# A change to a kernel

A Trainium2 kernel in raw Bass. Each change is traced through the code before it is run; then its result is given, and at the end why.

## The inputs

The reference program's inputs, by name, type and shape:

~~~text
L0_attn_x: float32 [16, 256, 128]
L0_attn_W_in: float32 [128, 512]
L0_attn_conv_w: float32 [4, 1, 256]
L0_attn_conv_b: float32 [256]
L0_attn_W_x: float32 [256, 96]
L0_attn_W_dt: float32 [64, 256]
L0_attn_b_dt: float32 [256]
L0_attn_A_log: float32 [256, 16]
L0_attn_D: float32 [256]
L0_attn_W_out: float32 [256, 128]
L0_ffn_gate_w: float32 [128, 64]
L0_ffn_gate_b: float32 [64]
L0_ffn_w1: float32 [64, 128, 512]
L0_ffn_b1: float32 [64, 512]
L0_ffn_w2: float32 [64, 512, 128]
L0_ffn_b2: float32 [64, 128]
~~~

## The kernel

This version passes the check below. Parts that the changes do not touch are left out, as marked.

~~~python
import concourse.bass as bass
from concourse import mybir
from contextlib import ExitStack
FP = mybir.dt.float32
BF = mybir.dt.bfloat16
HF = mybir.dt.float16
I32 = mybir.dt.int32
U32 = mybir.dt.uint32
ALU = mybir.AluOpType
ACT = mybir.ActivationFunctionType
P = 128
T = 4096
D = 128
NI = T // P
E = 64
CAP = 64
H = 512
HC = H // P
K = 3
PAIRS = E // 2
RING = 8
ROUNDS = PAIRS // RING
BS, SEQ = 16, 256
C2 = 2
NS = 16
DTR = 64
KC = 4
CH = 512
NQ = T // CH
EPS = 1e-5
SLOTS = 4
GS = NS // SLOTS
CW = P // SLOTS
NCG = C2 * P // CW
STEPS = 2 * NCG
RP = 7
PIECES = [(0, 4), (4, 8), (8, 16), (16, 24), (24, 32)]
OUT_PIECES = [(0, 8), (8, 16), (16, 24), (24, 28), (28, 32)]
PIECE = [next(q for q, (i0, i1) in enumerate(PIECES) if i0 <= 4 * g < i1) for g in range(8)]
class Sems:
    def __init__(self, ctx, nc, prefix):
        self._c, self._nc, self._p, self._d = ctx, nc, prefix, {}
    def again(self, use, totals):
        return Use(self, use, totals)
    def __call__(self, name):
        if name not in self._d:
            self._d[name] = self._c.enter_context(self._nc.semaphore(f"{self._p}_{name}"))
        return self._d[name]
class Use:
    def __init__(self, sems, use, totals):
        self._s, self._u, self._t = sems, use, totals
    def __call__(self, name):
        return self._s(name)
    def at(self, name, value):
        return self._s(name), self._u * self._t[name] + value
STAT_TOTALS = dict(stats=NI, meanvar=NI, rstd=6, root=1)
NEWTON = 13
LN_TOTALS = dict(normed=24, normed_act=8, transposed=8, xT=8)
MOE_TOTALS = dict(logits=5, m8=NI, ix8=NI, ixf=1, mdiff=1, gexp=1, gs=3, V=K, marks=2, mask=2, before=1, running=1,
# ... lines 60 to 62 left out
def macaron(nc, x_in, W_in, conv_w, conv_b, W_x, W_dt, b_dt, A_log, D_w, W_out,
            gate_w, gate_b, w1, b1, w2, b2, out):
    ctx = ExitStack()
    with ctx:
        def sb(name, shape, dt=FP):
            return ctx.enter_context(nc.sbuf_tensor(name, shape, dt))
        xn_dram = [nc.dram_tensor(f"xn_dram{f}", [T, D], FP).ap() for f in range(2)]
        y_dram = [nc.dram_tensor(f"y_dram{f}", [K * T, D], FP).ap() for f in range(2)]
        c_dram = nc.dram_tensor("c_dram", [NQ, NS, CH], FP).ap()
        dt_dram = nc.dram_tensor("dt_dram", [NQ, C2, P, CH], FP).ap()
        b2_dram = nc.dram_tensor("b2_dram", [3, E, D], BF).ap()
        X = sb("X", [P, NI, D])
        R1 = sb("R1", [P, 4096])
        R2 = sb("R2", [P, 4096])
        BIG = sb("BIG", [P, 32768])
# ... lines 78 to 92 left out
        BT = sb("BT", [P, 4, NS])
# ... lines 94 to 103 left out
        earlier = sb("earlier", [P, P], BF)
# ... lines 105 to 123 left out
        XN = R1[:, :].rearrange("p (i d) -> p i d", d=D)
        XT = R2[:, :]
# ... lines 126 to 130 left out
        V = R2[:, 0:3072].bitcast(BF).rearrange("p (k e i) -> p k e i", k=K, i=NI)
# ... lines 132 to 135 left out
        W = BIG[:, B0 + 2048:B0 + 5120].bitcast(HF).rearrange("p (k e i) -> p k e i", k=K, i=NI)
# ... lines 137 to 155 left out
        YK = BIG[:, 0:K * 4096].rearrange("p (k i d) -> p k i d", k=K, d=D)
# ... lines 157 to 160 left out
        HH = [BIG[:, 24576 + 1024 * u:25600 + 1024 * u].rearrange("p (h t) -> p h t", h=C2) for u in range(3)]
        SG = [BIG[:, 27648 + 1024 * u:28672 + 1024 * u].rearrange("p (h t) -> p h t", h=C2) for u in range(2)]
# ... lines 163 to 168 left out
        DT, DTU = [state_more[:, u, :].rearrange("p (h t) -> p h t", h=C2) for u in range(2)]
        dT = [small[:, 1024 * u:1024 * u + 1024].rearrange("p (k c) -> p k c", k=4) for u in range(2)]
        ps = ctx.enter_context(nc.psum_tensor("ps", [P, 8, 512], FP))
        L = ps[:, 0:5, :].rearrange("p g (k e) -> p (g k) e", e=E)[:, 4:4 + NI]
        G = Sems(ctx, nc, "g")
        M = Sems(ctx, nc, "m")
        moe_sems, ln_sems = Sems(ctx, nc, "e"), Sems(ctx, nc, "l")
        MST = M.again(0, STAT_TOTALS)
        F = [moe_sems.again(n, MOE_TOTALS) for n in range(2)]
        LNS = [ln_sems.again(n, LN_TOTALS) for n in range(2)]
        LST = [ln_sems.again(n, STAT_TOTALS) for n in range(2)]
# ... lines 180 to 182 left out
        def inverse_root(e, S, i0, i1, n):
            def step(instruction):
                nonlocal n
                n += 1
                instruction.then_inc(S("rstd"), 1)
                e.wait_ge(*S.at("rstd", n))
# ... lines 189 to 192 left out
            for k in range(3):
                step(nc.vector.tensor_tensor(y, r, r, ALU.mult))
                step(nc.vector.scalar_tensor_tensor(out=z, in0=y, scalar=-0.5, in1=v, op0=ALU.mult, op1=ALU.mult))
                step(nc.vector.scalar_tensor_tensor(out=r, in0=z, scalar=1.5, in1=r, op0=ALU.add, op1=ALU.mult))
            step(nc.vector.scalar_tensor_tensor(out=nmr[:, i0:i1], in0=mv[:, i0:i1, 0], scalar=-1.0, in1=r,
                                                op0=ALU.mult, op1=ALU.mult))
        def root_vector(e, S, i0, i1, n, m):
            def step(instruction):
                nonlocal n
                n += 1
                instruction.then_inc(S("rstd"), 1)
                e.wait_ge(*S.at("rstd", n))
# ... lines 205 to 207 left out
            step(nc.vector.reciprocal(r, z))
            step(nc.vector.tensor_tensor(y, r, r, ALU.mult))
            step(nc.vector.scalar_tensor_tensor(out=z, in0=y, scalar=-0.5, in1=v, op0=ALU.mult, op1=ALU.mult))
            step(nc.vector.scalar_tensor_tensor(out=r, in0=z, scalar=1.5, in1=r, op0=ALU.add, op1=ALU.mult))
            step(nc.vector.scalar_tensor_tensor(out=nmr[:, i0:i1], in0=mv[:, i0:i1, 0], scalar=-1.0, in1=r,
                                                op0=ALU.mult, op1=ALU.mult))
        def root_scalar(e, S, i0, i1, n):
            e.wait_ge(*S.at("rstd", n + 1))
            nc.scalar.activation(rs[:, 2, i0:i1], rs[:, 0, i0:i1], ACT.Sqrt).then_inc(S("root"), 1)
        def ln_stats(e, S, g0, g1, before_stats=None):
            for g in range(g0, g1 + 1):
                for i in range(4 * g, 4 * g + 4) if g < g1 else ():
                    if before_stats:
                        before_stats(i)
                    nc.vector.bn_stats(st[:, i, :], X[:, i, :]).then_inc(S("stats"), 1)
                for i in range(4 * g - 4, 4 * g) if g > g0 else ():
                    e.wait_ge(*S.at("stats", i + 1))
                    nc.vector.bn_aggr(mv[:, i, :], st[:, i, :]).then_inc(S("meanvar"), 1)
        def ln_vector(e, S, g0, before_stats=None):
            ln_stats(e, S, g0, 8, before_stats)
            e.wait_ge(*S.at("meanvar", NI))
            root_vector(e, S, 0, NI, 0, 0)
        def ln_normalise(e, S):
            for i in range(NI):
                if i % 4 < 3:
                    nc.vector.tensor_scalar(XN[:, i, :], X[:, i, :], mv[:, i, 0:1], rstd[:, i:i + 1],
                                            ALU.subtract, ALU.mult).then_inc(S("normed"), 1)
        def ln_scalar(e, S, ST):
            root_scalar(e, ST, 0, NI, 0)
            e.wait_ge(*ST.at("rstd", STAT_TOTALS["rstd"]))
            for i in range(3, NI, 4):
                nc.scalar.activation(XN[:, i, :], X[:, i, :], ACT.Identity, bias=nmr[:, i:i + 1],
                                     scale=rstd[:, i:i + 1]).then_inc(S("normed_act"), 1)
        def ln_transpose(e, S, g):
            e.wait_ge(*S.at("normed", 3 * g + 3))
            e.wait_ge(*S.at("normed_act", g + 1))
            if g >= 3:
                e.wait_ge(*S.at("xT", g - 2))
            for k in range(4):
                last = nc.tensor.transpose(ps[:, 5 + g % 3, k * P:(k + 1) * P], XN[:, 4 * g + k, :], ident[:, :])
            last.then_inc(S("transposed"), 1)
        def ln_copy(e, S, g):
            e.wait_ge(*S.at("transposed", g + 1))
            src = ps[:, 5 + g % 3, :].rearrange("d (k p) -> d k p", k=4)
            dst = XT.rearrange("d (i p) -> d i p", i=NI)[:, 4 * g:4 * g + 4, :]
            nc.scalar.activation(dst, src, ACT.Copy).then_inc(S("xT"), 1)
        EARLY = (2, 3)
        def weights(name, f, r, s):
            if type(r) is int and r == ROUNDS - 1 and s in EARLY:
                b = RING + EARLY.index(s)
                return b, G(f"{name}_{b}"), 16 * (f + 1)
            loads = ROUNDS - (s in EARLY)
            return s, G(f"{name}_{s}"), 16 * (loads * f + r + 1) + (16 * (ROUNDS * f + r + 1) if name == "w2" else 0)
        def moe_sync(e, S, f):
            def load_w1(r, s):
                b, loaded, _ = weights("w1", f, r, s)
                e.dma_start(w1s[b], w1v[bass.ds(RING * r + s, 1)].rearrange("o d a h -> (o d) a h"))\
                    .then_inc(loaded, 16)
            def load_w2(r, s):
                b, loaded, _ = weights("w2", f, r, s)
                e.dma_start(wbuf[b][:, 1024:2048].rearrange("p (a h) -> p a h", a=2),
                            w2v[bass.ds(RING * r + s, 1)].rearrange("o p a h -> (o p) a h")).then_inc(loaded, 16)
            def load_b2(r, s):
                e.dma_start(b2s[s], b2v[bass.ds(RING * r + s, 1)].rearrange("o w a d -> (o w) a d")).then_inc(G(f"w2_{s}"), 16)
            def reload_w1(j, s, r):
                if not (type(r) is int and r == ROUNDS - 1 and s in EARLY):
                    e.wait_ge(*S.at("h_psum", j - RING + 1))
                    load_w1(r, s)
            def reload_w2(j, s, r):
                e.wait_ge(*S.at("y_psum", j - RING + 1))
                load_b2(r, s)
                if not (type(r) is int and r == ROUNDS - 1 and s in EARLY):
                    load_w2(r, s)
# ... lines 281 to 294 left out
            for k in range(K):
                e.dma_start(y_dram[f][k * T:(k + 1) * T, :].rearrange("(p i) d -> p i d", p=P),
                            zeros[:, :].unsqueeze(1).broadcast_to([P, 32, 128])).then_inc(S("zeroed"), 16)
            for s in range(2):
                reload_w1(RING + s, s, 1)
# ... lines 300 to 307 left out
        def moe_scalar(e, S, LS, f, between=None):
# ... lines 309 to 315 left out
            def xt_copy(j, s, r):
                e.wait_ge(*S.at("x_psum", j + 1))
                if not (type(j) is int and j < 2):
                    e.wait_ge(*S.at("h_psum", j - 1))
                nc.scalar.activation(xt[s % 2], ps[:, 7 * (s % 2), 0:P], ACT.Copy).then_inc(S("xt"), 1)
            def gelu(j, s, r):
                e.wait_ge(*S.at("hb", j + 1))
                if not (type(j) is int and j < 2):
                    e.wait_ge(*S.at("y_psum", j - 1))
                nc.scalar.activation(hT[s % 2].rearrange("p c n -> p (c n)"), hb[s % 2], ACT.Gelu)\
                    .then_inc(S("hT"), 1)
            def gate_diagonals(j, s, r):
                if f == 1 and s % 4 == 3:
                    return
                for k in range(K):
                    nc.scalar.activation(gdiag[k][:, bass.ds(P * j, P)], ident[:, :], ACT.Copy,
                                         scale=gate[:, bass.ds(j, 1), k]).then_inc(S("gdiag"), 1)
# ... lines 333 to 338 left out
        def pipeline(e, ring, rounds, stages, start=0):
            def one(r):
                for s in range(ring):
                    for lead, do in stages:
                        j, slot, rr = ring * r + s + lead, (s + lead) % ring, r + (s + lead) // ring
                        if type(r) is int and not 0 <= j < ring * rounds:
                            continue
                        do(j, slot, rr)
            one(start)
            with e.Fori(start + 1, rounds - 1) as r:
                one(r)
            one(rounds - 1)
        def moe_tensor(e, S, LS, f, between=None):
            def tiles(g):
                return range(max(0, 8 * g - 4), min(NI, 8 * g + 4))
            def logits(g):
                e.wait_ge(*LS.at("xT", min(8, 2 * g + 1)))
                for i in tiles(g):
                    last = nc.tensor.matmul(L[:, i, :], XT[:, i * P:i * P + P], gw[:, :],
                                            start=False, stop=(i == tiles(g)[-1]))
                last.then_inc(S("logits"), 1)
            def keep_clock(bank, count):
                for _ in range(count):
                    nc.tensor.matmul(ps[:, bank, :], ones[:, :], ones[:, :].unsqueeze(1).broadcast_to([P, 4, P]),
                                     start=True, stop=True)
            if f == 0:
                e.wait_ge(G("ones"), 3)
                keep_clock(5, 10)
                e.wait_ge(G("gwb"), 32)
            else:
                e.wait_ge(M("scanned"), STEPS * NQ)
                e.wait_ge(M("y"), 2 * NQ)
            for g in range(5):
                n = len(tiles(g))
                nc.tensor.matmul(L[:, tiles(g)[0]:tiles(g)[0] + n, :], one[:, :],
                                 gb[:, :].unsqueeze(1).broadcast_to([1, n, E]), start=True, stop=False)
            keep_clock(5, 6 if f == 0 else 12)
            if f == 1:
                e.wait_ge(M("x"), NQ)
# ... lines 378 to 419 left out
            def later(j):
                return not (type(j) is int and j < 2)
            def t_in(j, s, r):
                e.wait_ge(G(f"gathered{s}"), 16 * (ROUNDS * f + r + 1))
                if later(j):
                    e.wait_ge(*S.at("xt", j - 1))
                nc.tensor.transpose(ps[:, 7 * (s % 2), 0:P], xg[s], ident[:, :]).then_inc(S("x_psum"), 1)
            def mm1(j, s, r):
                e.wait_ge(*S.at("xt", j + 1))
                b, loaded, count = weights("w1", f, r, s)
                e.wait_ge(loaded, count)
                if later(j):
                    e.wait_ge(*S.at("hs", j - 1))
                for a in range(2):
                    last = nc.tensor.matmul(ps[a * CAP:(a + 1) * CAP, 1 + s % 2, :], xt[s % 2][:, a * CAP:(a + 1) * CAP],
                                            w1s[b][:, a, :], start=True, stop=True)
                last.then_inc(S("h_psum"), 1)
            def ht(j, s, r):
                e.wait_ge(*S.at("hs", j + 1))
                if later(j):
                    e.wait_ge(*S.at("hb", j - 1))
                for c in range(HC):
                    last = nc.tensor.transpose(ps[:, 3 + s % 2, c * P:(c + 1) * P],
                                               hs[s % 2].rearrange("n (p c) -> n c p", c=HC)[:, c, :], ident[:, :])
                last.then_inc(S("ht_psum"), 1)
# ... lines 445 to 471 left out
        def gate_sums(e, S, f, g, part=None):
            tiles = 4 if f == 0 else 3
            if g == 0:
                e.wait_ge(*S.at("gdiag", K * (NI if f == 0 else NI // 4 * 3)))
                e.wait_ge(*S.at("yo", PAIRS))
            e.wait_ge(G(f"yk{PIECE[g]}"), 16 * K * (f + 1))
            if g >= 4:
                e.wait_ge(*S.at("x", g - 3))
            for i in (0, 1, 2, 3)[2 * part if part else 0:tiles if part != 0 else 2]:
                for k in range(K):
                    last = nc.tensor.matmul(ps[:, g % 4, i * P:(i + 1) * P],
# ... lines 483 to 486 left out
        def moe_vector(e, S, LS, f, before_stats=None):
            ln_vector(e, LST[f], 0 if f == 0 else 3, before_stats)
            ln_normalise(e, LS)
            for g in range(6):
                for i in range(max(0, 8 * g - 12), min(NI, 8 * g - 4)):
                    e.wait_ge(*S.at("m8", i + 1))
                    nc.vector.max_index(ix8[:, i, :], m8[:, i, :], L[:, i, :]).then_inc(S("ix8"), 1)
                for i in range(max(0, 8 * g - 4), min(NI, 8 * g + 4)):
                    e.wait_ge(*S.at("logits", g + 1))
                    nc.vector.max(m8[:, i, :], L[:, i, :]).then_inc(S("m8"), 1)
            e.wait_ge(*S.at("ix8", NI))
            nc.vector.tensor_copy(ixb[:, :, :].rearrange("p k (j q) -> p j q k", j=4),
                                  ix8[:, :, 0:K].rearrange("p (q j) k -> p j q k", j=4)).then_inc(S("ixf"), 1)
            nc.vector.tensor_tensor(gate[:, :, :], m8[:, :, 0:K], m8[:, :, 0:1].broadcast_to([P, NI, K]),
                                    ALU.subtract).then_inc(S("mdiff"), 1)
            e.wait_ge(*S.at("ixf", 1))
            e.wait_ge(G("code"), 3 + f)
            for k in range(K):
                nc.vector.tensor_tensor(V[:, k], iotaE, ixb[:, k, :].unsqueeze(1).broadcast_to([P, E, NI]),
                                        ALU.is_equal).then_inc(S("V"), 1)
            for k in range(1, K):
                e.wait_ge(*S.at("V", k + 1))
                if k > 1:
                    e.wait_ge(*S.at("marks", k - 1))
                nc.vector.tensor_tensor(marks, V[:, 0] if k == 1 else marks, V[:, k], ALU.add)\
                    .then_inc(S("marks"), 1)
            for k in range(K):
                nc.vector.tensor_tensor(W[:, k], V[:, k], number[:, :].unsqueeze(1).broadcast_to([P, E, NI]),
                                        ALU.mult).then_inc(S("W"), 1)
            e.wait_ge(*S.at("before", 1))
            e.wait_ge(*S.at("mask", 2))
            nc.vector.tensor_tensor_scan(running.rearrange("p e q -> p (e q)"), mask.rearrange("p e q -> p (e q)"),
                                         ps[:, 7, :], 0.0, ALU.mult, ALU.add).then_inc(S("running"), 1)
            e.wait_ge(*S.at("running", 1))
            prefix_j = prefix.rearrange("p e (j q) -> p j e q", j=4)
# ... lines 522 to 528 left out
            e.wait_ge(*S.at("prefix", 4))
            nc.vector.tensor_tensor(picked, V, prefix.unsqueeze(1).broadcast_to([P, K, E, NI]), ALU.mult)\
                .then_inc(S("picked"), 1)
            half = E // 2
# ... lines 533 to 538 left out
            for k in range(K):
                nc.vector.tensor_tensor(place[k], iotaE, picked[:, k, 0:1, :].broadcast_to([P, CAP, NI]),
                                        ALU.is_equal).then_inc(S("place"), 1)
            e.wait_ge(*S.at("gexp", 1))
# ... lines 543 to 546 left out
            nc.vector.scalar_tensor_tensor(out=gate[:, :, :], in0=gate[:, :, :], scalar=0.5,
                                           in1=gsum[:, :].unsqueeze(2).broadcast_to([P, NI, K]),
                                           op0=ALU.mult, op1=ALU.mult).then_inc(S("gs"), 1)
            sums = ps[:, 6, 0:K * E].rearrange("p (k e) -> p k e", k=K)
            e.wait_ge(*S.at("halves", 1))
            e.wait_ge(G("later_by"), 2 * K)
            nc.vector.scalar_tensor_tensor(out=codes, in0=sums, scalar=0.0, in1=later_by[:, :, :],
                                           op0=ALU.is_gt, op1=ALU.mult).then_inc(S("gathered_codes"), 1)
            e.wait_ge(*S.at("gathered_codes", 1))
            nc.vector.tensor_tensor(codes, sums, codes, ALU.add).then_inc(S("gathered_codes"), 1)
# ... lines 557 to 569 left out
            nc.vector.tensor_tensor(tok_idx[:, :], part[:, 0, :], part[:, 1, :], ALU.add).then_inc(S("decode"), 1)
            nc.vector.tensor_scalar(empty, whole, 0.0, float(2 * K * T), ALU.is_equal, ALU.mult).then_inc(S("decode"), 1)
            nc.vector.tensor_scalar(ci[:, :], ci[:, :], 12, 12, ALU.arith_shift_right, ALU.logical_shift_left)\
                .then_inc(S("decode"), 1)
# ... lines 574 to 577 left out
            def later(j):
                return not (type(j) is int and j < 2)
            def h_copy(j, s, r):
                e.wait_ge(*S.at("h_psum", j + 1))
                if later(j):
                    e.wait_ge(*S.at("ht_psum", j - 1))
                nc.vector.tensor_copy(hs[s % 2], ps[:, 1 + s % 2, :]).then_inc(S("hs"), 1)
            def bias1(j, s, r):
                e.wait_ge(*S.at("ht_psum", j + 1))
                if later(j):
                    e.wait_ge(*S.at("hT", j - 1))
                bias = b1T[:, bass.ds(2 * HC * j, 2 * HC)].unsqueeze(2).broadcast_to([P, 2 * HC, CAP])
                nc.vector.tensor_tensor(hb[s % 2].rearrange("p (c n) -> p c n", n=CAP),
                                        ps[:, 3 + s % 2, :].rearrange("p (c n) -> p c n", n=CAP), bias,
                                        ALU.add).then_inc(S("hb"), 1)
            def y_copy(j, s, r):
                e.wait_ge(*S.at("y_psum", j + 1))
                if f or not (type(r) is int and r == 0):
                    e.wait_ge(G(f"scattered{s}"), 16 * (ROUNDS * f + r))
                nc.vector.tensor_copy(yo[s], ps[:, 5 + s % 2, 0:D]).then_inc(S("yo"), 1)
# ... lines 598 to 601 left out
        def moe_sum(e, S, g):
            e.wait_ge(*S.at("sum", g + 1))
            t = X[:, 4 * g:4 * g + 4, :].rearrange("p i d -> p (i d)")
            nc.vector.tensor_tensor(t, t, ps[:, g % 4, :], ALU.add).then_inc(S("x"), 1)
        def moe_residual(e, S, f, g):
            i = 4 * g + 3
            e.wait_ge(G(f"yk{PIECE[g]}"), 16 * K * (f + 1))
            for k in range(K):
                if k:
                    e.wait_ge(*S.at("x4", K * g + k))
                nc.vector.scalar_tensor_tensor(out=X[:, i, :], in0=YK[:, k, i, :], scalar=gate[:, i, k:k + 1],
                                               in1=X[:, i, :], op0=ALU.mult, op1=ALU.add).then_inc(S("x4"), 1)
                if k == 0:
                    e.wait_ge(*S.at("sum", g + 1))
                    t = X[:, 4 * g:4 * g + 3, :].rearrange("p i d -> p (i d)")
                    nc.vector.tensor_tensor(t, t, ps[:, g % 4, 0:3 * D], ALU.add).then_inc(S("x"), 1)
# ... lines 618 to 627 left out
            def gather(j):
                s = j % RING
                if j >= RING:
                    e.wait_ge(*S.at("x_psum", j - RING + 1))
                nc.gpsimd.indirect_dma_start(
                    xg[s], None, xn_dram[f], bass.IndirectOffsetOnAxis(tok_idx[:, j:j + 1].bitcast(U32), 0),
                    bounds_check=T - 1, oob_is_err=False).then_inc(G(f"gathered{s}"), 16)
# ... lines 635 to 646 left out
        def wait(e, name, value):
            if value > 0:
                e.wait_ge(M(name), value)
        def place_of(n):
            return n // 8, n // 4 % 2, n % 4
        def mamba_sync(e):
            def load_rows(b, h):
                wait(e, f"dt_stored{h}", 16 * (b + 1))
                wait(e, "dA", STEPS * (b - 1) + 8 * h + 8)
                for slot in range(SLOTS):
                    e.dma_start(dtR[h][CW * slot:CW * slot + CW], dt_dram[b, h].rearrange("(j c) t -> c j t", j=SLOTS))\
                        .then_inc(M(f"dt_rows{h}"), 16)
            for b in range(-1, NQ):
                if b >= 0:
# ... lines 661 to 666 left out
                    for slot in range(SLOTS):
                        e.dma_start(Cf[b % 2][CW * slot:CW * slot + CW].rearrange("p g b t -> p (g b t)"),
                                    c_dram[b].rearrange("(s g) t -> s (g t)", s=SLOTS)[slot].unsqueeze(0)
                                    .broadcast_to([CW, GS * CH])).then_inc(M("c_loaded"), 16)
                    if b > 0:
                        load_rows(b, 0)
                    load_rows(b, 1)
                f = b + 1
                if f < NQ:
                    wait(e, "bc", f + 1)
                    for bb in range(2):
                        e.dma_start(c_dram[f].rearrange("n (b k s) -> n b k s", k=4, b=2)[:, bb],
                                    bc[NS:2 * NS, :].rearrange("n (k b s) -> n b k s", k=4, b=2)[:, bb])\
                            .then_inc(M("c_stored"), 16)
                    for h in range(C2):
                        wait(e, "dt", 2 * f + h + 1)
                        e.dma_start(dt_dram[f, h], DT[:, h, :]).then_inc(M(f"dt_stored{h}"), 16)
        def t_bank(f):
            return 7 if f == 1 else 6
        def raw_bank(f, h):
            return 5 - h if f == 1 else 6 - h
        def x_bank(b):
            return 4 + b if b < 2 else 7
        def mamba_tensor(e):
            def transposes(f):
                wait(e, "xn", f + 1)
                if f != 1:
                    wait(e, "gate", 2 * f - 2)
                for j in range(4):
                    last = nc.tensor.transpose(ps[:, t_bank(f), j * P:j * P + P], XNc[:, j, :], ident[:, :])
                last.then_inc(M("t_psum"), 1)
            def raw(f, h):
                if h == 0:
                    wait(e, "XT", f + 1)
                else:
                    wait(e, "y", 2 * f - 4)
                    if f == 1:
                        wait(e, "BT", 1)
                nc.tensor.matmul(ps[:, raw_bank(f, h), :], Wr[:, h * P:h * P + P], XTp[f % 2][:, :, KC - 1:KC - 1 + SEQ],
                                 start=True, stop=True).then_inc(M("raw_psum"), 1)
            def gates(b, h):
                wait(e, "dt", min(2 * NQ, 2 * b + 3 + h))
                nc.tensor.matmul(ps[:, 6 + h, :], Wg[:, h * P:h * P + P], XTp[b % 2][:, :, KC - 1:KC - 1 + SEQ],
                                 start=True, stop=True).then_inc(M("gate_psum"), 1)
            def x_proj(b):
                wait(e, "x", b - 2)
                if b != 1:
                    wait(e, "dtuT", 2 * b)
                wait(e, "h", b + 1)
                for h in range(C2):
                    last = nc.tensor.matmul(ps[0:DTR + 2 * NS, x_bank(b), :], Wx[:, h, :], HH[b % 3][:, h, :],
                                            start=(h == 0), stop=(h == C2 - 1))
                last.then_inc(M("x_psum"), 1)
            def block_of(row, k):
                return row.rearrange("p (k m) -> p k m", k=4)[:, k]
            def b_transposes(b):
                wait(e, "bc", b + 1)
                wait(e, "y", 2 * b - 3)
                wait(e, "BT", b)
                if b == 1:
                    wait(e, "tap", 12)
                for k in range(4):
                    last = nc.tensor.transpose(ps[:, 4, NS * k:NS * k + NS], block_of(bc[0:NS, :], k),
                                               ident[DTR:DTR + NS, DTR:DTR + NS])
                last.then_inc(M("bt_psum"), 1)
            def dt_proj(b, h):
                wait(e, "bc", b + 1)
                if b == 0 and h == 1:
                    wait(e, "XT", 2)
                if b == 1:
                    wait(e, "dt", h + 1)
                    wait(e, "dtuT", 2)
                nc.tensor.matmul(ps[:, 6 + h, :], Wdt[:, h * P:h * P + P], ts, start=True, stop=True)\
                    .then_inc(M("dt_psum"), 1)
            def dtu_transposes(b, m):
                wait(e, "dtu", 2 * b + 2)
                if m == 0:
                    wait(e, "gate", 2 * b)
                else:
                    wait(e, "dtuT", 2 * b + 1)
                for k in range(2):
                    for h in range(C2):
                        last = nc.tensor.transpose(ps[:, 7, C2 * P * k + P * h:C2 * P * k + P * h + P],
                                                   block_of(DTU[:, h, :], 2 * m + k), ident[:, :])
                last.then_inc(M("dtuT_psum"), 1)
            def dbu(st):
                q, n = divmod(st, STEPS)
                h, gp, j = place_of(n)
                c0 = P * h + CW * j
                wait(e, "scanned", st - 1)
                if st == 0:
                    e.wait_ge(*F[0].at("x", 8))
                if n == 0:
                    wait(e, "diag", 2 * q + 2)
                    wait(e, "diag_pool", q + 2)
                    wait(e, "diag_act", q)
                    wait(e, "dtuT", 2 * q + 2)
                for k in range(4):
                    for b in range(2):
                        for slot in range(SLOTS):
                            n0 = GS * slot + 2 * gp
                            last = nc.tensor.matmul(
                                ps[CW * slot:CW * slot + CW, 2 * (st % 2) + b, :]
                                .rearrange("p (g k s) -> p k g s", g=2, k=4)[:, k],
                                dT[q % 2][64 * b:64 * b + 64, k, c0:c0 + CW],
                                dB[q % 2][64 * b:64 * b + 64, k, n0:n0 + 2, :], start=True, stop=True)
                last.then_inc(M("dbu"), 1)
            def skip(q, h):
                if h == 0:
                    wait(e, "BT", min(NQ, q + 2))
                    wait(e, "y", 2 * q - 1)
                else:
                    wait(e, "tap", min(6 * NQ, 6 * q + 18))
                    wait(e, "y", 2 * q)
                wait(e, "h", q + 1)
                nc.tensor.matmul(ps[:, 4 + h, :], diagD[:, h, :], HH[q % 3][:, h, :], start=True, stop=False)\
                    .then_inc(M("skip"), 1)
            def sum_states(q, h, gp, g):
                st = STEPS * q + 8 * h + 4 * gp
                wait(e, "prod", st + 4)
                for j in range(SLOTS):
                    last = nc.tensor.matmul(ps[CW * j:CW * j + CW, 4 + h, :], fold32[:, :], prod[(st + j) % RP][:, :, g, :],
                                            start=False, stop=(gp == 1 and g == 1))
                if g == 1:
                    last.then_inc(M("summed"), 1)
            def residual(q):
                wait(e, "dtuT", min(2 * NQ, 2 * q + 6))
                wait(e, "x", q)
                if q == NQ - 1:
                    for _ in range(14):
                        nc.tensor.matmul(ps[:, 7, :], ones[:, :], ones[:, :].unsqueeze(1).broadcast_to([P, 4, P]),
                                         start=True, stop=True)
                nc.tensor.matmul(ps[:, 7, :], ident[:, :], X[:, 4 * q:4 * q + 4, :].rearrange("p j d -> p (j d)"),
                                 start=True, stop=False)
            def out_proj(q, j0, j1):
                if j0 == 0:
                    if q < NQ - 1:
                        residual(q)
                    wait(e, "y", 2 * q + 2)
                for j in range(j0, j1):
                    for h in range(C2):
                        last = nc.tensor.matmul(ps[:, 7, P * j:P * j + P],
                                                SG[q % 2][:, h, P * j:P * j + P],
                                                Wout[:, h, :], start=False, stop=(j == 3 and h == C2 - 1))
                if j1 == 4:
                    last.then_inc(M("o_psum"), 1)
            for _ in range(14):
                nc.tensor.matmul(ps[:, 7, :], ones[:, :], ones[:, :].unsqueeze(1).broadcast_to([P, 4, P]),
                                 start=True, stop=True)
            for g in range(3):
                gate_sums(e, F[0], 0, g)
            e.wait_ge(M("pads"), 3)
            e.wait_ge(G("mw"), 16 * 6)
            e.wait_ge(M("diagD"), C2)
            transposes(0)
            gate_sums(e, F[0], 0, 3, 0)
# ... lines 823 to 905 left out
        def mamba_scalar(e):
            def normalise(q):
                wait(e, "t_psum", q)
                if q < 3:
                    wait(e, "rstd", (6, 12, 12 + NEWTON)[q])
                for j in range(4):
                    i = 4 * q + j
                    last = nc.scalar.activation(XNc[:, j, :], X[:, i, :], ACT.Identity, bias=nmr[:, i:i + 1],
                                                scale=rstd[:, i:i + 1])
                last.then_inc(M("xn"), 1)
            def xt_copy(f):
                wait(e, "t_psum", f + 1)
                wait(e, "gate_psum", 2 * f - 2)
                nc.scalar.activation(XTp[f % 2][:, :, KC - 1:].rearrange("d b (p j) -> d b p j", j=4),
                                     ps[:, t_bank(f), :].rearrange("d (j b p) -> d b p j", j=4, b=2), ACT.Copy)\
                    .then_inc(M("XT"), 1)
            def raw_copy(f, h):
                wait(e, "raw_psum", 2 * f + h + 1)
                wait(e, "skip", 2 * f - 4)
                nc.scalar.activation(HH[f % 3][:, h, :], ps[:, raw_bank(f, h), :], ACT.Identity, bias=vcol[:, h, 0:1],
                                     scale=vcol[:, h, 1 + KC:2 + KC]).then_inc(M("raw"), 1)
            def gate_copy(b, h):
                wait(e, "gate_psum", 2 * b + h + 1)
                wait(e, "o_psum", b - 1)
                nc.scalar.activation(SG[b % 2][:, h, :].rearrange("p (j t) -> p j t", j=4),
                                     ps[:, 6 + h, :].rearrange("p (t j) -> p j t", j=4), ACT.Copy).then_inc(M("gate"), 1)
            def silu_of(f):
                wait(e, "tap", 6 * f + 6)
                nc.scalar.activation(HH[f % 3], HH[f % 3], ACT.Silu).then_inc(M("h"), 1)
            def silus(q, f, run, front):
                if front:
                    silu_of(f)
                if run:
                    wait(e, "gate", 2 * q + 2)
                    nc.scalar.activation(SG[q % 2], SG[q % 2], ACT.Silu).then_inc(M("sg"), 1)
                nc.scalar.preload_act_table_set("natural_log_exp_and_others")
            def x_parts(b):
                wait(e, "x_psum", b + 1)
                wait(e, "dt_psum", 2 * b)
                nc.scalar.activation(ts[0:DTR, :], ps[0:DTR, x_bank(b), :], ACT.Copy)
                wait(e, "bt_psum", b)
                wait(e, "c_stored", 32 * b)
                nc.scalar.activation(bc.rearrange("n (k b s) -> n b k s", k=4, b=2),
                                     ps[DTR:DTR + 2 * NS, x_bank(b), :].rearrange("n (b k s) -> n b k s", k=4, b=2),
                                     ACT.Copy).then_inc(M("bc"), 1)
            def softplus_rest(b, h):
                m = 2 * b + h + 1
                wait(e, "dt_psum", m)
                wait(e, "dtuT_psum", 2 * b)
                z = DTU[:, h, :]
                nc.scalar.activation(z, ps[:, 6 + h, :], ACT.Abs).then_inc(M("soft"), 1)
                wait(e, "soft", 3 * m - 2)
                nc.scalar.activation(z, z, ACT.Exp, scale=-1.0).then_inc(M("soft"), 1)
                wait(e, "soft", 3 * m - 1)
                nc.scalar.activation(z, z, ACT.Ln, bias=1.0).then_inc(M("soft"), 1)
            def bt_copy(b):
                wait(e, "bt_psum", b + 1)
                wait(e, "diag", 2 * b)
                wait(e, "diag_pool", b and b + 1)
                wait(e, "diag_act", b - 1)
                nc.scalar.activation(BT[:, :, :], ps[:, 4, 0:4 * NS].rearrange("p (k n) -> p k n", k=4), ACT.Copy)\
                    .then_inc(M("BT"), 1)
            def dtu_copy(b, m):
                wait(e, "dtuT_psum", 2 * b + m + 1)
                nc.scalar.activation(dT[b % 2][:, 2 * m:2 * m + 2], ps[:, 7, :].rearrange("p (k c) -> p k c", k=2),
                                     ACT.Copy).then_inc(M("dtuT"), 1)
            def x_copy(q):
                wait(e, "o_psum", q + 1)
                nc.scalar.activation(X[:, 4 * q:4 * q + 4, :].rearrange("p j d -> p (j d)"), ps[:, 7, :], ACT.Copy)\
                    .then_inc(M("x"), 1)
            def diagonal(b, n0, n1):
                wait(e, "BT", b + 1)
                wait(e, "dbu", STEPS * (b - 1))
                for n in range(n0, n1):
                    last = nc.scalar.activation(dB[b % 2][:, 3, n, :], fold64[:, :], ACT.Copy, scale=BT[:, 3, n:n + 1])
                if n1 == NS:
                    last.then_inc(M("diag_act"), 1)
            def decays(st):
# ... lines 984 to 1040 left out
                    if n == 2 and back:
                        dtu_copy(b, 0)
                    if n == 3 and front:
                        xt_copy(f)
                    if n == 4 and back:
                        dtu_copy(b, 1)
                    if n == 5 and front:
                        raw_copy(f, 0)
                    if n == 6 and front:
                        raw_copy(f, 1)
                    if n == 8 and q + 3 < NQ:
                        normalise(q + 3)
                    if n == 9 and q >= 1:
                        x_copy(q - 1)
                    if n == 9 and (run or front):
                        silus(q, f, run, front)
                    if n == 11 and front:
                        x_parts(f)
                    if n == 12 and front:
                        softplus_rest(f, 0)
                    if n == 13 and front:
                        softplus_rest(f, 1)
                    if n == 14 and front:
                        bt_copy(f)
                    if n == 15 and back:
                        gate_copy(b, 0)
                        gate_copy(b, 1)
            nc.scalar.preload_act_table_set("sqrt_and_others")
            x_copy(NQ - 1)
        def mamba_vector(e):
            def stats(i0, i1):
                for i in range(i0, i1):
                    if i % 4 == 0:
                        e.wait_ge(*F[0].at("x", i // 4 + 1))
                    nc.vector.bn_stats(st[:, i, :], X[:, i, :]).then_inc(M("stats"), 1)
                for i in range(i0, i1):
                    wait(e, "stats", i + 1)
                    nc.vector.bn_aggr(mv[:, i, :], st[:, i, :]).then_inc(M("meanvar"), 1)
            def statistics(i0, i1, n):
                wait(e, "meanvar", i1)
                inverse_root(e, MST, i0, i1, n)
            for u in range(2):
                nc.vector.memset(XTp[u][:, :, 0:KC - 1], 0.0).then_inc(M("pads"), 1)
            nc.vector.memset(ts[DTR:DTR + 1, :], 1.0).then_inc(M("pads"), 1)
            def diagonal(b, k):
                wait(e, "BT", b + 1)
                wait(e, "dbu", STEPS * (b - 1))
                nc.vector.tensor_tensor(dB[b % 2][:, k], fold64[:, :].unsqueeze(1).broadcast_to([P, NS, 64]),
                                        BT[:, k, :].unsqueeze(2).broadcast_to([P, NS, 64]), ALU.mult)\
                    .then_inc(M("diag"), 1)
            def tap(f, h, k):
                back = KC - 1 - k
                if k:
                    wait(e, "tap", 6 * f + 3 * h + k)
                else:
                    wait(e, "raw", 2 * f + h + 1)
                o = HH[f % 3][:, h, :].rearrange("p (b t) -> p b t", b=2)[:, :, back:]
                row = ps[:, raw_bank(f, h), :].rearrange("p (b t) -> p b t", b=2)[:, :, 0:SEQ - back]
                nc.vector.scalar_tensor_tensor(out=o, in0=row, scalar=vcol[:, h, 2 + k:3 + k], in1=o,
                                               op0=ALU.mult, op1=ALU.add).then_inc(M("tap"), 1)
            def dt(b, h):
                wait(e, "soft", 3 * (2 * b + h + 1))
                wait(e, f"dt_stored{h}", 16 * b)
                nc.vector.scalar_tensor_tensor(out=DT[:, h, :], in0=ps[:, 6 + h, :], scalar=0.0, in1=DTU[:, h, :],
                                               op0=ALU.max, op1=ALU.add).then_inc(M("dt"), 1)
            def y_out(q, h):
                wait(e, "summed", 4 * q + 2 * h + 2)
                wait(e, "sg", q + 1)
                g = SG[q % 2][:, h, :].rearrange("p (j t) -> p j t", j=4)
                nc.vector.tensor_tensor(g, ps[:, 4 + h, :].rearrange("p (t j) -> p j t", j=4), g, ALU.mult)\
                    .then_inc(M("y"), 1)
            def scan(st):
                wait(e, "dA", st + 1)
                wait(e, "dbu", st + 1)
                wait(e, "prod", st - 2)
                u = 2 * (st % 2)
                nc.vector.tensor_tensor_scan(state[st % 3], dA[:, st % 6].rearrange("p b g t -> p (b g t)"),
                                             ps[:, u:u + 2, :].rearrange("p b n -> p (b n)"), 0.0, ALU.mult, ALU.add)\
                    .then_inc(M("scanned"), 1)
            def last_times_c():
                st = STEPS * NQ - 1
                wait(e, "scanned", st + 1)
                wait(e, "c_loaded", 16 * SLOTS * NQ)
                wait(e, "summed", (st - RP) // 4 + 1)
                gp = place_of(STEPS - 1)[1]
                nc.vector.tensor_tensor(prod[st % RP], state[st % 3].rearrange("p (b g t) -> p b g t", b=2, g=2),
                                        Cf[(NQ - 1) % 2][:, 2 * gp:2 * gp + 2].rearrange("p g b t -> p b g t"),
                                        ALU.mult).then_inc(M("prod"), 1)
            moe_sum(e, F[0], 0)
            stats(0, 4)
            wait(e, "meanvar", 4)
            root_vector(e, MST, 0, 4, 0, 0)
            moe_sum(e, F[0], 1)
            stats(4, 8)
# ... lines 1135 to 1155 left out
            for q in range(NQ + 1):
                b, f = q + 1, q + 2
                run, prev, back, front = 0 <= q < NQ, q >= 1, 0 <= b < NQ, f < NQ
                for n in range(STEPS):
# ... lines 1160 to 1163 left out
                    if q >= 1 and n == 0 and back:
                        dt(b, 1)
                    if n - (3 if q == 0 else 0) in (0, 1) and back:
                        diagonal(b, n - (3 if q == 0 else 0))
                    if q == NQ and n == 0:
                        last_times_c()
# ... lines 1170 to 1179 left out
        def mamba_residual_ahead(e, i):
            if i % 4 == 0:
                e.wait_ge(M("x"), i // 4 + 1)
        def mamba_pool(e):
            def times_c(st):
                q, n = divmod(st, STEPS)
                gp = place_of(n)[1]
                wait(e, "scanned", st + 1)
                if n == 0:
                    wait(e, "c_loaded", 16 * SLOTS * (q + 1))
                if st >= RP:
                    wait(e, "summed", (st - RP) // 4 + 1)
                nc.gpsimd.tensor_tensor(prod[st % RP], state[st % 3].rearrange("p (b g t) -> p b g t", b=2, g=2),
                                        Cf[q % 2][:, 2 * gp:2 * gp + 2].rearrange("p g b t -> p b g t"), ALU.mult)\
                    .then_inc(M("prod"), 1)
            def dtu(b, h):
                wait(e, "dt", 2 * b + h + 1)
                wait(e, "h", b + 1)
                nc.gpsimd.tensor_tensor(DTU[:, h, :].rearrange("p (k b s) -> p b k s", k=4, b=2),
                                        DT[:, h, :].rearrange("p (b k s) -> p b k s", k=4, b=2),
                                        HH[b % 3][:, h, :].rearrange("p (b k s) -> p b k s", k=4, b=2), ALU.mult)\
                    .then_inc(M("dtu"), 1)
            def diagonal(b, k):
                wait(e, "BT", b + 1)
                wait(e, "dbu", STEPS * (b - 1))
                nc.gpsimd.tensor_tensor(dB[b % 2][:, k], fold64[:, :].unsqueeze(1).broadcast_to([P, NS, 64]),
                                        BT[:, k, :].unsqueeze(2).broadcast_to([P, NS, 64]), ALU.mult)\
                    .then_inc(M("diag_pool"), 1)
            for q in range(-2, NQ):
# ... lines 1209 to 1286 left out
            def expert_numbers():
                nc.gpsimd.iota(iotaE, pattern=[[1, E], [0, NI]], base=0, channel_multiplier=0,
                               allow_small_or_imprecise_dtypes=True).then_inc(G("code"), 1)
# ... lines 1290 to 1328 left out
        def _(e):
            nc.scalar.preload_act_table_set("sqrt_and_others")
            moe_scalar(e, F[0], LNS[0], 0, constants_scalar)
            e.wait_ge(G("A"), 2)
            mamba_scalar(e)
            moe_scalar(e, F[1], LNS[1], 1)
        @block.vector
        def _(e):
            for k in range(K):
                for t in range(2):
                    nc.vector.memset(later_by[t * CAP:(t + 1) * CAP, k, :], float(T * k + T // 2 * t))\
                        .then_inc(G("later_by"), 1)
            moe_vector(e, F[0], LNS[0], 0, lambda i: e.wait_ge(G(f"x{i // 8}"), 32) if i % 8 == 0 else None)
            mamba_vector(e)
            moe_vector(e, F[1], LNS[1], 1, lambda i: mamba_residual_ahead(e, i))
            for g in range(8):
                moe_residual(e, F[1], 1, g)
        @block.tensor
        def _(e):
            e.wait_ge(G("ident"), 1)
            moe_tensor(e, F[0], LNS[0], 0, constants_tensor)
            mamba_tensor(e)
            moe_tensor(e, F[1], LNS[1], 1)
_INS = ['L0_attn_x', 'L0_attn_W_in', 'L0_attn_conv_w', 'L0_attn_conv_b', 'L0_attn_W_x', 'L0_attn_W_dt',
        'L0_attn_b_dt', 'L0_attn_A_log', 'L0_attn_D', 'L0_attn_W_out', 'L0_ffn_gate_w', 'L0_ffn_gate_b',
        'L0_ffn_w1', 'L0_ffn_b1', 'L0_ffn_w2', 'L0_ffn_b2']
_OUTS = [((BS, SEQ, D), 'float32')]
def kernel(**inputs):
# ... lines 1357 to 1361 left out
    for name in _INS:
        a = _np.ascontiguousarray(inputs[name])
        arrays[f"in_{name}"] = a
        args.append(nc.dram_tensor(f"in_{name}", a.shape, mybir.dt.from_np(a.dtype), kind="ExternalInput").ap())
    for i, (shape, dtype) in enumerate(_OUTS):
        dt = mybir.dt.from_np(_np.dtype(dtype))
        args.append(nc.dram_tensor(f"out_{i}", shape, dt, kind="ExternalOutput").ap())
# ... lines 1369 to 1372 left out
~~~

## The check

Each version is built for the chip and then run in the instruction-level simulator with its race detector on. The run must end, and the outputs must be finite and agree with the reference within bounds. A version can fail by a data race, a semaphore race, a deadlock, NaN or inf, wrong values, a read of memory that it has not written, or a refusal by the build. The simulator fills memory that was never written with NaN and refuses most reads of bytes that still belong to an earlier tile. The race detector takes semaphore waits and drains, with what follows from them, as order. Queue order serves between TensorE's matmuls and transposes, except in the row-tile case below; on another engine it does not order a compute instruction's write after an earlier compute instruction's read, whatever the distance. It also counts as data races, when nothing orders them, two engines on one PSUM bank and 32-partition quadrant, reads included; two matmuls from different row tiles of one tiling mode into one bank and quadrant; and two Pool instructions in which different Q7 cores both read or both write the same 16 partitions, the cores being counted from each operand's start partition. A wait on an engine's compute instruction covers its earlier compute instructions. Most reads of SBUF or PSUM bytes last written under another tensor's name are refused, padding included.

## Change 1, to the kernel above

~~~diff
--- before.py
+++ after.py
@@ -774,6 +774,8 @@
             def skip(q, h):
                 if h == 0:
                     wait(e, "BT", min(NQ, q + 2))
+                    if q >= 1:
+                        wait(e, "diag", 2 * min(NQ, q + 2))
                     wait(e, "y", 2 * q - 1)
                 else:
                     wait(e, "tap", min(6 * NQ, 6 * q + 18))
@@ -1083,10 +1085,15 @@
                 nc.vector.memset(XTp[u][:, :, 0:KC - 1], 0.0).then_inc(M("pads"), 1)
             nc.vector.memset(ts[DTR:DTR + 1, :], 1.0).then_inc(M("pads"), 1)
             def diagonal(b, k):
-                wait(e, "BT", b + 1)
+                if b < 2:
+                    wait(e, "BT", b + 1)
+                    column = BT[:, k, :]
+                else:
+                    wait(e, "bt_psum", b + 1)
+                    column = ps[:, 4, NS * k:NS * k + NS]
                 wait(e, "dbu", STEPS * (b - 1))
                 nc.vector.tensor_tensor(dB[b % 2][:, k], fold64[:, :].unsqueeze(1).broadcast_to([P, NS, 64]),
-                                        BT[:, k, :].unsqueeze(2).broadcast_to([P, NS, 64]), ALU.mult)\
+                                        column.unsqueeze(2).broadcast_to([P, NS, 64]), ALU.mult)\
                     .then_inc(M("diag"), 1)
             def tap(f, h, k):
                 back = KC - 1 - k
~~~

### Trace

1. The hunks.
- Hunk 1, `skip(q, 0)` on TensorE: for q >= 1 adds a wait on `M("diag")` >= 2·min(8, q+2) before the matmul into PSUM bank 4.
- Hunk 2, vector `diagonal(b, k)`: for b >= 2 the wait on `BT` becomes a wait on `bt_psum` >= b+1. The operand becomes `ps[:, 4, 16k:16k+16]` instead of SBUF `BT[:, k, :]`. For b < 2 nothing changes.

2. Legality of the new operand. `ps[:, 4, 16k:16k+16]` is fp32 [128, 16], broadcast to [128, 16, 64]. `fold64` is the other input and `ps` is the only printed PSUM tensor, so the instruction has one PSUM input, which VectorE allows. The writer is `b_transposes(b)`, under the name `ps`, into columns 0..63. Vector k is 0 or 1, so columns 0..31 are read. `bt_psum` >= b+1 orders the read after that write.

3. The vector schedule. `if n - (3 if q == 0 else 0) in (0, 1) and back: diagonal(b, ...)` with b = q+1. `diagonal(b, 0/1)` therefore runs in trip q = b−1, at n = 0 and 1. For b = 2 that is q = 1, and for b = 7 it is q = 6. Each b gives two increments: `dbu` waits on `"diag", 2 * q + 2`, so block b ends at 2b+2, and the total is 16.

4. The other reader of bank 4. `bt_copy(b)` on ScalarE waits on `"bt_psum", b + 1` and reads `ps[:, 4, 0:64]` on all 128 partitions. It sits at `n == 14 and front: bt_copy(f)`. The `q + 3` and `q - 1` indices fit f = q+2, so `bt_copy(2)` runs at q = 0, n = 14. Are this read and the new VectorE read ordered?
- `bt_copy(2)` waits on `bt_psum` 3, `diag` 4, `diag_pool` 3 and `diag_act` 1. `diag` 4 covers only b = 0 and 1, so ScalarE's read is not placed after `diagonal(2, ·)`.
- `diagonal(2, 0)` waits on `bt_psum` 3 and `dbu` 16. The wait on `BT` 3, the only direct order, has gone.

5. Is there an indirect order through earlier waits?
- `dbu` 16 is `dbu(15)`, the last step of q = 0. It waits on `scanned` 14. `scan(13)` waits on `dA` 14 from `decays`, which runs ahead: `dA[:, st % 6]` has 6 slots. A `dA` count of 14 comes at or before step 13, ahead of `bt_copy` at n = 14.
- VectorE's `scan(15)` waits on `dA` 16, from `decays(15)`. Its place in the ScalarE loop is in left-out lines (984 to 1040). With a ring of 6 it can be issued ahead of n = 14.
- `dt(2, 1)`, just before at n = 0, waits on `soft` 18. That is `softplus_rest(2, 1)` at n = 13, one step before `bt_copy(2)`, so it does not cover it.
- TensorE's `skip(q, 0)` waits on `BT` min(8, q+2). `skip(0, 0)` needs `BT` 2 only. `skip(1, 0)` needs `BT` 3, but it now waits on `diag` 6, so it comes after the diagonals.
- `y_out(0, h)` waits on `summed` and `sg` 1. `sg` comes from n = 9, again before n = 14.
No printed wait puts `BT` 3 before `diagonal(2, 0)`. Both engines read bank 4, on all four quadrants. The Trainium skill's "PSUM — Partial Sum Buffer" states that a ScalarE read with a VectorE read on one bank and quadrant collides, and the detector counts it.

6. The write after the read. `skip(1, 0)` overwrites bank 4 with `start=True`. It waits on `diag` 6, which is `diagonal(2, 0)` and `diagonal(2, 1)`, so the pair is ordered. The middle trip q = 3 waits on 10, covering b = 4. For q = 6, min(8, 8) gives 16, covering b = 7. For q = 7 it is again 16, which is reachable. `b_transposes(b+1)` waits on `y` 2b−1, which is `y_out(b−1, 0)`. That follows `sum_states` after `skip(b−1, 0)`, so it also follows the diagonals.

7. Can the new wait hang? `skip(1, 0)` needs `diagonal(2, 1)` at VectorE q = 1, n = 1. That needs `bt_psum` 3 and `dbu` 16, plus the scans ahead of it, which need `dbu` 17 or 18. `b_transposes(2)` already precedes `skip(1, 0)`, because `BT` 3 depends on it. The position of `skip` against `dbu(16)` and `dbu(17)` lies in left-out lines (823 to 905). `skip(1, 0)` already waits on `y` 1, a VectorE event after the q = 0 scans, and `sum_states` for q = 1 starts only at `prod` 20. The printed lines show no cycle.

8. `bt_copy(b+1)` still waits on `diag` 2b+2, and the Pool and ScalarE diagonals keep their `BT` waits. SBUF `BT` is unaffected.

9. Weighing. The operand is legal, the data is written before it is read, and the overwrite is closed by hunk 1. The fault left is the pair `bt_copy(2)` and `diagonal(2, 0)` on bank 4, with no printed order between them. It recurs for b = 3 to 7. It is met at q = 1, n = 0, before the new `skip` wait could matter. The forecast is a PSUM bank conflict reported as a data race, with a hang from left-out ordering a lesser possibility.

Verdict before the run: it fails with a data race (chance of passing: 20 in 100).

### Result

The version failed with a data race.

~~~text
PsumBankConflict: PSUM bank conflict (core 0): DVE READ(ps) and the earlier Activation READ(ps) both use PSUM bank 4, partitions 0-31, and nothing orders them: the earlier instruction is Activation instruction #307 and engine DVE is only synchronized with Activation instructions through #304.
Prior Instruction I-2455 : ACT Activation wait:S[m_diag_act]>=1 out=[dt.float32@BT_set:[[64, 128], [1, 64]]] in=[dt.float32@ps_set+2048:[[4096, 128], [1, 64]], 0, 1, 0] func=ActivationFunctionType.Copy  update:S[m_BT]++1
Current Instruction I-4665 : DVE TensorTensor wait:S[m_dbu]>=16 out=[dt.float32@BIG_set+16384:[[32768, 128], [1, 1024]]] in=[dt.float32@fold64_set:[[64, 128], [0, 16], [1, 64]], dt.float32@ps_set+2048:[[4096, 128], [1, 16], [0, 64]]] op=AluOpType.mult  update:S[m_diag]++1
~~~

## Trying a fix

Steps 4 and 5 found this. I-2455, Activation #307 with `m_diag_act` >= 1, is `bt_copy(2)`; I-4665, with `m_dbu` >= 16, is `diagonal(2, 0)`, ordered only through #304. Waiting on `BT` b+1 orders both reads for every b from 2 to 7.

~~~diff
--- before.py
+++ after.py
@@ -1090,5 +1090,5 @@
                     column = BT[:, k, :]
                 else:
-                    wait(e, "bt_psum", b + 1)
+                    wait(e, "BT", b + 1)
                     column = ps[:, 4, NS * k:NS * k + NS]
                 wait(e, "dbu", STEPS * (b - 1))
~~~

`BT` b+1 is raised by `bt_copy(b)`, itself behind `bt_psum` b+1, so one wait covers the transposes and ScalarE's read. The PSUM operand and the `diag` wait in `skip` stay. The `BT` wait is the kernel's original one and needs no diagonal of block b. The remaining risk is a hang: the place of `skip(1, 0)` among the `dbu` steps is left out, and `diag` 6 may need a later one. A pass is more likely. Chance of passing: 70 in 100.

The patched version passed the check.

The pass confirms that `BT` b+1 orders the VectorE read after `bt_copy(b)`, and that the hang feared over left-out lines is absent in the simulator; the patched version was not run on a chip. The patch cures the fault and keeps the PSUM operand and the `diag` wait in `skip`, which was not tested alone. It gives up starting `diagonal(b, k)` before `bt_copy(b)` has finished.

## Why change 1 failed

The deciding rule, in the Trainium skill's "PSUM — Partial Sum Buffer", is that two engines may not use one bank and quadrant at once, reads included. In the original kernel `diagonal` read SBUF `BT` after the `BT` wait, so VectorE left that bank alone here.

On a chip (not run), overlap of the two reads would, by that page, raise `PSUM_COLLISION` (status 1004) and mostly return wrong data.

The trace in hindsight. The forecast was right, by the right cause; steps 4 and 5 decided it. Step 7's "after the q = 0 scans" goes beyond the printed waits: `y` 1 needs `summed` 2, hence `prod` 8, which covers only scans 0 to 7, and the place of `y_out` is left out. Step 3's n = 0 and 1 holds for b >= 2 only; for b = 1 the quoted line gives n = 3 and 4.

Steps that rested on left-out lines: step 2 (`fold64` not in PSUM), step 4 (f = q+2 on ScalarE), step 5 (the place of `decays`), step 6 (`sum_states` after `skip(b-1, 0)` in TensorE's order), step 7 (`skip` against `dbu`; scans needing `dbu` 17 or 18).

The message settles step 5's doubt: no indirect wait reaches `bt_copy(2)`. The recurrence for b = 3 to 7 was not reached in the failing version.

To carry over. When a read moves from an SBUF copy to the PSUM bank that the copy came from, check that waits, direct or through other engines and in either direction, order it against the read of that bank and quadrant by the copying engine, where that is another engine. A wait on the TensorE producer alone leaves the two readers unordered.
